# A change to a kernel

A Trainium2 kernel in Tile for eight cores. Each change is traced through the code before it is run; then its result is given, and at the end why.

## The inputs

From the reference program:

~~~python
kernel_name = 'mk_decoder_preln_d1_seqx_r4_ea51df'
~~~

The reference program's inputs, by name, type and shape, before any split over the cores:

~~~text
x: bfloat16 [4, 1024, 256]
ctx_1024: bfloat16 [4, 64, 256]
L0_attn_W_qkv: bfloat16 [256, 768]
L0_attn_b_qkv: bfloat16 [768]
L0_attn_W_out: bfloat16 [256, 256]
L0_attn_b_out: bfloat16 [256]
L0_xattn_Wq: bfloat16 [256, 256]
L0_xattn_bq: bfloat16 [256]
L0_xattn_Wk: bfloat16 [256, 256]
L0_xattn_bk: bfloat16 [256]
L0_xattn_Wv: bfloat16 [256, 256]
L0_xattn_bv: bfloat16 [256]
L0_xattn_Wo: bfloat16 [256, 256]
L0_xattn_bo: bfloat16 [256]
L0_ffn_W_fc: bfloat16 [1024, 256]
L0_ffn_ln_w: bfloat16 [1024]
L0_ffn_ln_b: bfloat16 [1024]
L0_ffn_W_proj: bfloat16 [256, 1024]
~~~

## The kernel

This version passes the check below. Lines that stand in the diff are not repeated here, as marked.

~~~python
import numpy as np
import concourse.bass as bass
from concourse import mybir
F32 = mybir.dt.float32
BF16 = mybir.dt.bfloat16
ACTF = mybir.ActivationFunctionType
ALU = mybir.AluOpType
AXX = mybir.AxisListType.X
P = 128
E = 256
H = 16
# ... lines 12 to 21 stand in the diff
    base = arm.logical - arm.logical % 8
    src = logical_to_physical_core_id(base + src_rank, arm.node_id_4)
    dst = logical_to_physical_core_id(base + dst_rank, arm.node_id_4)
    pa = PhysicalAddress.from_phys(dst, node_id=arm.node_id_4)
    return pa.pnc, pa.rid, get_dma_mask_from_physical(src, dst)
def kernel(tc, ins, outs):
    from contextlib import ExitStack
    with ExitStack() as st:
        build(tc, ins, outs[0], st)
def build(tc, ins, out, st):
    nc = tc.nc
    V, A, T, G = nc.vector, nc.scalar, nc.tensor, nc.gpsimd
    cpool = st.enter_context(tc.tile_pool(name="const", bufs=1))
    wpool = st.enter_context(tc.tile_pool(name="work", bufs=2))
    ppool = st.enter_context(tc.tile_pool(name="probs", bufs=8))
    psS = st.enter_context(tc.tile_pool(name="psS", bufs=2, space=bass.MemoryType.PSUM))
    psO = st.enter_context(tc.tile_pool(name="psO", bufs=1, space=bass.MemoryType.PSUM))
    psX = st.enter_context(tc.tile_pool(name="psX", bufs=1, space=bass.MemoryType.PSUM))
    psM = st.enter_context(tc.tile_pool(name="psM", bufs=2, space=bass.MemoryType.PSUM))
    def misc(shape, dt=F32):
        return psM.tile(shape, dt, name="misc")
    def bigp(shape):
        return psS.tile(shape, F32, name="S")
# ... lines 45 to 75 stand in the diff
    V.memset(mhalf[:], -0.5)
    ones_row = const([1, P], BF16, "ones_row")
    V.memset(ones_row[:], 1.0)
    ones_b = const([P, P], BF16, "ones_b")
# ... lines 80 to 91 stand in the diff
        ve = wpool.tile([P, n], F32, name="ln_ve")
        V.tensor_scalar(ve[:], var, LN_EPS, None, ALU.add)
# ... lines 94 to 183 stand in the diff
        tp = misc([P, 2, E], BF16)
        for o in range(2):
            for k in range(2):
                T.transpose(tp[:, k, o * P:(o + 1) * P], src[:, o, k * P:(k + 1) * P], ident)
        V.tensor_copy(dst[:], tp[:])
        return dst
    def prep_x():
        lr = const([P, 2, P], BF16, "lr")
        sc = const([P, 2], F32, "bsc")
        V.tensor_scalar(sc[:], cols[:, 0:2], 1.0 / 16.0, None, ALU.mult)
        for k in range(2):
            V.tensor_scalar(lr[:, k, :], ones_b[:], sc[:, k:k + 1], None, ALU.mult)
        yield
        bp = misc([P, E])
        for k in range(2):
            T.matmul(bp[:], lhsT=lr[:, k, :], rhs=wout[:, k, :], start=(k == 0), stop=False)
        T.matmul(bp[:], lhsT=ones_row[:], rhs=rows[:, 1, :], start=False, stop=True)
        b1 = const([P, E], F32, "b1")
        V.tensor_copy(b1[:], bp[:])
        W["b1"] = b1
        yield
        ctxT = const([P, 2, 2, 64], BF16, "ctxT")
        ctp = misc([P, 2, 64], BF16)
        for k in range(2):
            T.transpose(ctp[:, k, :], ctxt[:, k * P:(k + 1) * P], cst[0:64, 0:64])
        V.tensor_copy(ctxT[:], ctp[:].unsqueeze(2).to_broadcast([P, 2, 2, 64]))
        yield
        wkT = transpose_w(wk2, "wkT")
        yield
        K2m = const([P, 2, 8, 64], BF16, "K2m")
        k2 = misc([P, 2, 64])
        for c in range(2):
            for k in range(2):
                T.matmul(k2[:, c, :], lhsT=wkT[:, k, c * P:(c + 1) * P], rhs=ctxT[:, k, 0, :],
                         start=(k == 0), stop=(k == 1))
        k2s = const([P, 2, 64], BF16, "k2s")
        V.tensor_copy(k2s[:], k2[:])
        for c in range(2):
            V.tensor_tensor(K2m[:, c], k2s[:, c, :].unsqueeze(1).to_broadcast([P, 8, 64]),
                            cst[:, 128:136].unsqueeze(2).to_broadcast([P, 8, 64]), ALU.mult)
        yield
        W["A"] = const([P, 2, 2, 512], BF16, "A2")
        for c in range(2):
            for k in range(2):
                ap = misc([P, 512])
                T.matmul(ap[:], lhsT=wq2[:, c, k * P:(k + 1) * P], rhs=K2m[:, c].rearrange("p h m -> p (h m)"),
                         start=True, stop=True)
                V.tensor_copy(W["A"][:, k, c, :], ap[:])
                yield
        cb = misc([P, 8])
        for pr in range(8):
            c, g = pr // 4, pr % 4
            T.matmul(cb[:, pr:pr + 1], lhsT=K2m[:, c, 2 * g:2 * g + 2, :], rhs=cols[:, 4 + c:5 + c],
                     start=True, stop=True)
        ecb = const([P, 8], F32, "ecb")
        A.activation(ecb[:], cb[:], ACTF.Exp, scale=0.25)
        yield
        wvT = transpose_w(wv2, "wvT")
        yield
        v2 = misc([P, E])
        for k in range(2):
            T.matmul(v2[:], lhsT=ctxT[:, k, :, :], rhs=wvT[:, k, :], start=(k == 0), stop=(k == 1))
        v2v = v2[:].rearrange("p (pr two d) -> p pr two d", two=2, d=16)
        for i in range(2):
            hs = slice(64 * i, 64 * i + 64)
            V.tensor_tensor(V2x[hs, :, i, 0:16], v2v[hs, :, i, :],
                            ecb[hs].unsqueeze(2).to_broadcast([64, 8, 16]), ALU.mult)
            V.tensor_copy(V2x[hs, :, i, 16:17], ecb[hs].unsqueeze(2))
        yield
        W["woT"] = transpose_w(wo2, "woT")
        yield
        bp = misc([1, E])
        for k in range(2):
            T.matmul(bp[:], lhsT=cols[:, 2 + k:3 + k], rhs=W["woT"][:, k, :], start=(k == 0), stop=False)
        T.matmul(bp[:], lhsT=ones_row[0:1, 0:1], rhs=rows[:, 2, :], start=False, stop=True)
        W["b2"] = const([1, E], BF16, "b2")
        V.tensor_copy(W["b2"][:], bp[:])
# ... lines 261 to 368 stand in the diff
        V.reciprocal(r[:], Ov[:, :, 16])
        ao = wpool.tile([P, E], BF16, name="ao")
        V.tensor_tensor(ao[:].rearrange("p (h d) -> p h d", d=16), Ov[:, :, 0:16],
                        r[:].unsqueeze(2).to_broadcast([P, H, D]), ALU.mult)
        return ao
    def evac(dst, src, tail):
        if tail:
            A.activation(dst, src, ACTF.Copy)
        else:
            V.tensor_copy(dst, src)
    def transpose_act(src, name, tail):
        tp = misc([P, 2, P], BF16)
        for k in range(2):
            T.transpose(tp[:, k, :], src[:, k * P:(k + 1) * P], ident)
        dst = wpool.tile([P, 2, P], BF16, name=name)
        evac(dst[:], tp[:], tail)
        return dst
    def ln_stats(src):
        bs = wpool.tile([P, 6], F32, name="c_bs")
        mv = wpool.tile([P, 2], F32, name="c_mv")
        V.bn_stats(bs[:], src)
        V.bn_aggr(mv[:], bs[:])
        return mv, rstd_pool(mv[:, 1:2], 1)
    def ln_norm(src, mv, rs):
        xn = wpool.tile([P, E], BF16, name="c_xn")
        V.tensor_scalar(xn[:], src, mv[:, 0:1], rs[:], ALU.subtract, ALU.mult)
        return xn
    xn3T = [const([P, 2, P], BF16, f"xn3T{b}") for b in range(4)]
    x2c = [const([P, E], F32, f"x2c{b}") for b in range(4)]
    yout = [const([P, E], BF16, f"yout{b}") for b in range(4)]
    def chain(b, O):
        tail = b == 3
        ao = normalise(O)
        while "xb" not in W:
            yield
        X = psX.tile([P, E], F32, name="X")
        T.matmul(X[:], lhsT=ident, rhs=xb[:, b, :], start=True, stop=False, skip_group_check=True)
        yield
        aoT = transpose_act(ao, "aoT", tail)
        yield
        for k in range(2):
            T.matmul(X[:], lhsT=aoT[:, k, :], rhs=wout[:, k, :], start=False, stop=(k == 1), skip_group_check=True)
        mv, rs = ln_stats(X[:])
        yield
        xn = ln_norm(X[:], mv, rs)
        while "A" not in W:
            yield
        yield
        xn2T = transpose_act(xn, "xn2T", tail)
        yield
        while "b2" not in W:
            yield
        W["x", b] = (xn2T, X)
        while ("O2", b) not in W:
            yield
        yield
        O2 = W["O2", b]
        ao2 = normalise(O2)
        yield
        ao2T = transpose_act(ao2, "ao2T", False)
        yield
        for k in range(2):
            T.matmul(X[:], lhsT=ao2T[:, k, :], rhs=W["woT"][:, k, :], start=False, stop=(k == 1),
# ... lines 432 to 442 stand in the diff
            T.transpose(tp[:, k, :], xn3[:, k * P:(k + 1) * P], ident)
# ... lines 444 to 449 stand in the diff
        S = bigp([P, 8, P])
        for pr in range(8):
            c, g = pr // 4, pr % 4
            for k in range(2):
                T.matmul(S[:, pr, :], lhsT=W["A"][:, k, c, g * P:(g + 1) * P], rhs=xn2T[:, k, :],
                         start=(k == 0), stop=(k == 1))
        T.matmul(X[:], lhsT=ones_row[:], rhs=W["b2"][:], start=False, stop=False, skip_group_check=True)
        Stile["x", b] = S
    def x_exp(b):
        pt = wpool.tile([P, 8, P], BF16, name="pt2")
        A.activation(pt[:], Stile.pop(("x", b))[:], ACTF.Exp, scale=0.25)
        return pt
    def x_PV(b, pt):
        O2 = misc([P, 512])
        for pr in range(8):
            T.matmul(O2[:, pr * 34:(pr + 1) * 34], lhsT=pt[:, pr, :], rhs=V2x[:, pr, :, :],
                     start=(pr == 0), stop=True, skip_group_check=True)
        W["O2", b] = O2
    def ffn(b):
        Gt = wpool.tile([P, 8, P], BF16, name="G")
        G2 = wpool.tile([P, 8, P], BF16, name="G2")
        S = bigp([P, 8, P])
        for hf in range(2):
# ... lines 473 to 479 stand in the diff
        yield
        for hf in range(2):
            hs = slice(hf * 4, hf * 4 + 4)
# ... lines 483 to 489 stand in the diff
                     skip_group_check=True)
        yield
        sm = wpool.tile([P, 3], F32, name="sm")
        V.tensor_scalar(sm[:], y[:, 256:259], 1.0 / HID, None, ALU.mult)
        var = wpool.tile([P, 1], F32, name="var")
        V.scalar_tensor_tensor(var[:], sm[:, 0:1], sm[:, 1:2], sm[:, 2:3], ALU.mult, ALU.add)
# ... lines 496 to 501 stand in the diff
    every = [const([P, 8, E], BF16, f"every{b}") for b in range(4)]
    ov = out[:, :, :].flatten_outer_dims().rearrange("(r p t) d -> p r t d", r=8, t=4)
    def send(cc, blocks, sem):
        for arm in tc.SwitchCoreId([mybir.EngineType.Pool, mybir.EngineType.SP], n=128):
            r = arm.logical % 8
            pid, rid, mask = peer(arm, r, 0)
            for b in blocks:
                cc.remote_dma(every[b][:, r, :], yout[b][:], remote_sem=cc.sems[sem],
                              pid=pid, routing_id=rid, dma_engine_mask=mask)
            if r == 0:
                n = len(blocks) * sum(bin(peer(arm, s, 0)[2]).count("1") for s in range(8))
# ... lines 513 to 526 stand in the diff
        pt = ppool.tile([P, 8, P], BF16, name="pt")
# ... lines 528 to 540 stand in the diff
            next(g)
            return True
        except StopIteration:
            return False
    class Lane:
        def __init__(self):
            self.q = []
        def add(self, g):
            self.q.append(g)
        def pump(self, n):
            while self.q and n > 0:
                if step(self.q[0]):
                    n -= 1
                else:
                    self.q.pop(0)
        def run(self):
            while self.q:
                self.pump(1)
    def qmasks(u):
        for c in range(2):
# ... lines 561 to 618 stand in the diff
                if i >= 16 and i % 16 == 9:
                    stream.append(("x", i // 16 - 1))
            stream.append(("x", 3))
            def j_S(job):
                if job[0] == "t":
                    emit_S(job[1])
                else:
                    while job not in W:
                        la.pump(1)
                    x_S(job[1])
            fs = [ffn(b) for b in range(3)]
            for n, job in enumerate(stream):
                i = job[1]
                is_t = job[0] == "t"
                pt = emit_exp(i) if is_t else x_exp(i)
                if job == ("t", 63):
                    emit_PV(i, pt)
                    la.run()
                    c3 = chain(3, Ob[3])
# ... lines 638 to 643 stand in the diff
                if n + 2 < len(stream) and stream[n + 2] != ("x", 3):
                    j_S(stream[n + 2])
                if is_t:
                    emit_PV(i, pt)
                else:
                    x_PV(i, pt)
                if not is_t:
                    continue
                b = i // 16
# ... lines 653 to 662 stand in the diff
            step(c3)
            step(fs[0])
            step(c3)
            step(fs[0])
            step(fs[2])
            step(c3)
            step(fs[1])
            while step(c3):
                pass
            f3 = ffn(3)
            step(f3)
# ... lines 674 to 680 stand in the diff
~~~

## The check

Each version is built for the chip and then run in the instruction-level simulator with its race detector on. The run must end, and the outputs must be finite and agree with the reference within bounds. A version can fail by a data race, a semaphore race, a deadlock, NaN or inf, wrong values, a read of memory that it has not written, or a refusal by the build. The simulator fills memory that was never written with NaN and refuses most reads of bytes that still belong to an earlier tile. Tile gives a tile its slot at its first write; tiles of one tag take their slots in the order in which the code first writes them, while other ready work may be reordered; a deadlock over slots is found when the kernel is built.

## Change 1, to the kernel above

~~~diff
--- before.py
+++ after.py
@@ -12,10 +12,15 @@
 D = 16
 HID = 1024
 LN_EPS = 1e-5
+ALL8 = ("core_a", "core_b", "hbm")
 def input_shard_spec():
     return {
-        "x": (("core_a", "core_b"), None, None),
+        "x": (("core_a", "core_b"), "hbm", None),
         "ctx_1024": (("core_a", "core_b"), None, None),
+        "L0_ffn_W_fc": (ALL8, None),
+        "L0_ffn_W_proj": (None, ALL8),
+        "L0_ffn_ln_w": (ALL8,),
+        "L0_ffn_ln_b": (ALL8,),
     }
 def peer(arm, src_rank, dst_rank):
     from concourse.libnrt import PhysicalAddress, get_dma_mask_from_physical, logical_to_physical_core_id
@@ -45,31 +50,28 @@
     def const(shape, dt, name):
         return cpool.tile(shape, dt, name=name)
     A.preload_act_table_set("natural_log_exp_and_others")
-    x = ins["x"][0]
-    xv = x.rearrange("(s p t) d -> p s t d", s=2, t=4)
-    xu = [const([P, 2, E], BF16, f"xu{u}") for u in range(4)]
-    hm = np.zeros((P, 128 + 8 + 4), np.float32)
+    xv = ins["x"][0].rearrange("(p t) d -> p t d", t=4)
+    xt = [const([P, n, E], BF16, f"xt{i}") for i, n in enumerate((1, 1, 2))]
+    xs = [xt[0][:, 0, :], xt[1][:, 0, :], xt[2][:, 0, :], xt[2][:, 1, :]]
+    hm = np.zeros((P, 136), np.float32)
     hm[:, :128] = np.eye(P)
     for p in range(P):
         hm[p, 128 + p // 16] = 1.0
-        hm[p, 136 + (p % 64) // 16] = 1.0
     import ml_dtypes
     cst_d = nc.inline_tensor(hm.astype(ml_dtypes.bfloat16), name="cst_d")
-    cst = const([P, 140], BF16, "cst")
+    cst = const([P, 136], BF16, "cst")
     ident = cst[:, 0:128]
     wq = ins["L0_attn_W_qkv"][:, :].rearrange("(k p) n -> p k n", p=P)
     wqkv = [const([P, 2, E], BF16, f"wqkv{i}") for i in range(3)]
-    nc.sync.dma_start(out=xu[0][:], in_=xv[:, :, 0, :])
+    rows = const([1, 3, E], BF16, "rows")
+    nc.sync.dma_start(out=xt[0][:], in_=xv[:, 0:1, :])
     A.dma_start(out=wqkv[0][:], in_=wq[:, :, 0:256])
     nc.sync.dma_start(out=cst[:], in_=cst_d[:, :])
+    A.dma_start(out=rows[:, 0, :], in_=ins["L0_attn_b_qkv"][0:256].unsqueeze(0))
+    nc.sync.dma_start(out=xt[1][:], in_=xv[:, 1:2, :])
     A.dma_start(out=wqkv[1][:], in_=wq[:, :, 256:512])
-    rows = const([1, 3, E], BF16, "rows")
-    A.dma_start(out=rows[:, 0, :], in_=ins["L0_attn_b_qkv"][0:256].unsqueeze(0))
+    nc.sync.dma_start(out=xt[2][:], in_=xv[:, 2:4, :])
     nc.sync.dma_start(out=wqkv[2][:], in_=wq[:, :, 512:768])
-    for u in range(1, 4):
-        nc.sync.dma_start(out=xu[u][:], in_=xv[:, :, u, :])
-    half_pe = T.partition_id() % 2
-    half_sp = nc.sync.partition_id() % 2
     epsc = const([P, 1], F32, "epsc")
     V.memset(epsc[:], LN_EPS)
     mhalf = const([P, 2], F32, "mhalf")
@@ -80,12 +82,15 @@
     V.memset(ones_b[:], 1.0)
     ones_f = const([P, P], F32, "ones_f")
     V.memset(ones_f[:], 1.0)
-    Vx = [const([P, 2, H, 17], BF16, f"Vx{u}") for u in range(4)]
-    for u in range(4):
-        V.memset(Vx[u][:, :, :, 16:17], 16.0)
+    KV = [const([P, 2, 528], BF16, f"KV{g}") for g in range(4)]
+    for g in range(2):
+        V.memset(KV[g][:, :, 256:528].rearrange("p s (h e) -> p s h e", e=17)[:, :, :, 16:17], 16.0)
+    def Kap(t, c):
+        return KV[t // 2][:, t % 2, c * P:(c + 1) * P]
+    def Vap(t):
+        return KV[t // 2][:, t % 2, 256:528].rearrange("p (h e) -> p h e", e=17)
     mask8 = const([P, 8, P], BF16, "mask8")
-    KT = [const([P, 2, E], BF16, f"KT{u}") for u in range(4)]
-    xnT = [const([P, 2, 2, P], BF16, f"xnT{u}") for u in range(4)]
+    xnT = [const([P, 2, P], BF16, f"xnT{u}") for u in range(4)]
     Qm = [const([P, 2, 8, P], BF16, f"Qm{u}") for u in range(4)]
     QT = [const([P, 2, P], BF16, f"QT{u}") for u in range(4)]
     def rstd_pool(var, n):
@@ -94,90 +99,73 @@
         rs = wpool.tile([P, n], F32, name="ln_rs")
         G.tensor_tensor(rs[:], ve[:], mhalf[:, :n], ALU.pow)
         return rs
-    def unit_stats(u):
-        mv = wpool.tile([P, 2, 2], F32, name="u_mv")
-        for s in range(2):
-            bs = wpool.tile([P, 6], F32, name="u_bs")
-            V.bn_stats(bs[:], xu[u][:, s, :])
-            V.bn_aggr(mv[:, s, :], bs[:])
-        return mv
-    def unit_norm(u, mv, rs):
-        xn = wpool.tile([P, 2, E], BF16, name="u_xn")
-        for s in range(2):
-            V.tensor_scalar(xn[:, s, :], xu[u][:, s, :], mv[:, s, 0:1], rs[:, s:s + 1], ALU.subtract, ALU.mult)
+    def stats(t, mv):
+        bs = wpool.tile([P, 6], F32, name="u_bs")
+        V.bn_stats(bs[:], xs[t])
+        V.bn_aggr(mv, bs[:])
+    def rstd_act(mv, n):
+        lg = wpool.tile([P, n], F32, name="u_lg")
+        A.activation(lg[:], mv, ACTF.Ln, bias=epsc[:])
+        rs = wpool.tile([P, n], F32, name="u_rs")
+        A.activation(rs[:], lg[:], ACTF.Exp, scale=-0.5)
+        return rs
+    def unit_norm(t, mean, rs):
+        xn = wpool.tile([P, E], BF16, name="u_xn")
+        V.tensor_scalar(xn[:], xs[t], mean, rs, ALU.subtract, ALU.mult)
         return xn
-    def unit_T(xn, k):
+    def unit_T(t, xn):
         tp = misc([P, 2, P], BF16)
-        for s in range(2):
-            T.transpose(tp[:, s, :], xn[:, s, k * P:(k + 1) * P], ident)
-        return tp
-    def unit_q(u, q):
+        for k in range(2):
+            T.transpose(tp[:, k, :], xn[:, k * P:(k + 1) * P], ident)
+        V.tensor_copy(xnT[t][:], tp[:])
+    def unit_q_bias(q):
+        for c in range(2):
+            T.matmul(q[:, c * P:(c + 1) * P], lhsT=rows[0:1, 0, c * P:(c + 1) * P], rhs=ones_row[:],
+                     start=(c == 0), stop=False, skip_group_check=True)
+    def unit_q(t, q):
         for c in range(2):
             for k in range(2):
-                T.matmul(q[:, c * P:(c + 1) * P], lhsT=wqkv[0][:, k, c * P:(c + 1) * P],
-                         rhs=xnT[u][:, k, bass.ds(half_pe, 1), :], start=(k == 0), stop=False)
-            T.matmul(q[:, c * P:(c + 1) * P], lhsT=rows[0:1, 0, c * P:(c + 1) * P], rhs=ones_row[:],
-                     start=False, stop=True)
-    def unit_k(u, kk, c):
-        for k in range(2):
-            T.matmul(kk[:, c * 256:(c + 1) * 256], lhsT=wqkv[1][:, k, c * P:(c + 1) * P],
-                     rhs=xnT[u][:, k].rearrange("p s q -> p (s q)"), start=(k == 0), stop=(k == 1))
-    def unit_v(u):
-        v = misc([P, 2, E])
-        for s in range(2):
+                T.matmul(q[:, c * P:(c + 1) * P], lhsT=wqkv[0][:, k, c * P:(c + 1) * P], rhs=xnT[t][:, k, :],
+                         start=False, stop=(k == 1), skip_group_check=True)
+    def unit_k(t, kk):
+        for c in range(2):
             for k in range(2):
-                T.matmul(v[:, s, :], lhsT=xnT[u][:, k, s, :], rhs=wqkv[2][:, k, :], start=(k == 0), stop=(k == 1))
-        V.tensor_copy(Vx[u][:, :, :, 0:16], v[:].rearrange("p s (h d) -> p s h d", d=16))
+                T.matmul(kk[:, c * P:(c + 1) * P], lhsT=wqkv[1][:, k, c * P:(c + 1) * P], rhs=xnT[t][:, k, :],
+                         start=(k == 0), stop=(k == 1))
+    def unit_v(t):
+        v = misc([P, E])
+        for k in range(2):
+            T.matmul(v[:], lhsT=xnT[t][:, k, :], rhs=wqkv[2][:, k, :], start=(k == 0), stop=(k == 1))
+        V.tensor_copy(Vap(t)[:, :, 0:16], v[:].rearrange("p (h d) -> p h d", d=16))
     def qmask(u, c, j):
         hs = slice(j * 4, j * 4 + 4)
         V.tensor_tensor(Qm[u][:, c, hs, :], QT[u][:, c, :].unsqueeze(1).to_broadcast([P, 4, P]),
                         mask8[:, hs, :], ALU.mult)
-    def unit(u, mv):
-        rs = rstd_pool(mv[:, :, 1], 2)
-        yield
-        xn = unit_norm(u, mv, rs)
-        yield
-        for k in range(2):
-            tp = unit_T(xn, k)
-            V.tensor_copy(xnT[u][:, k], tp[:])
-        yield
-        kk = misc([P, 512])
-        for c in range(2):
-            unit_k(u, kk, c)
-        V.tensor_copy(KT[u][:].rearrange("p c q -> p (c q)"), kk[:])
-        yield
-        unit_v(u)
-        yield
-        q = misc([P, 256])
-        unit_q(u, q[:])
-        V.tensor_copy(QT[u][:].rearrange("p c q -> p (c q)"), q[:])
-        yield
     def load_w(name):
         t = const([P, 2, E], BF16, "w_" + name)
         nc.sync.dma_start(out=t[:], in_=ins[name][:, :].rearrange("(k p) n -> p k n", p=P))
         return t
+    fcs = const([P, E], BF16, "fcs")
+    nc.sync.dma_start(out=fcs[:], in_=ins["L0_ffn_W_fc"][:, :])
+    pjs = const([P, 2, P], BF16, "pjs")
+    nc.sync.dma_start(out=pjs[:], in_=ins["L0_ffn_W_proj"][:, :].rearrange("(k p) h -> p k h", p=P))
+    wout = load_w("L0_attn_W_out")
     ctxt = const([64, E], BF16, "ctxt")
     nc.sync.dma_start(out=ctxt[:], in_=ins["ctx_1024"][0])
     wk2 = load_w("L0_xattn_Wk")
+    wq2 = load_w("L0_xattn_Wq")
     wv2 = load_w("L0_xattn_Wv")
-    wout = load_w("L0_attn_W_out")
-    xres = const([P, 4, E], BF16, "xres")
-    nc.sync.dma_start(out=xres[:], in_=xv[:, bass.ds(half_sp, 1), :, :])
-    wq2 = load_w("L0_xattn_Wq")
     wo2 = load_w("L0_xattn_Wo")
-    wfc = const([P, 8, E], BF16, "wfc")
-    nc.sync.dma_start(out=wfc[:], in_=ins["L0_ffn_W_fc"][:, :].rearrange("(p t) d -> p t d", t=8))
-    wpj = const([P, 2, HID], BF16, "wpj")
-    nc.sync.dma_start(out=wpj[:], in_=ins["L0_ffn_W_proj"][:, :].rearrange("(k p) n -> p k n", p=P))
     cols = const([P, 6], BF16, "cols")
+    lnwb = const([P, 2], BF16, "lnwb")
     G.dma_start(out=cols[:, 0:2], in_=ins["L0_attn_b_qkv"][512:768].rearrange("(c p) -> p c", p=P))
-    G.dma_start(out=cols[:, 2:4], in_=ins["L0_xattn_bv"][:].rearrange("(c p) -> p c", p=P))
-    G.dma_start(out=cols[:, 4:6], in_=ins["L0_xattn_bq"][:].rearrange("(c p) -> p c", p=P))
     G.dma_start(out=rows[:, 1, :], in_=ins["L0_attn_b_out"][:].unsqueeze(0))
-    G.dma_start(out=rows[:, 2, :], in_=ins["L0_xattn_bo"][:].unsqueeze(0))
-    lnwb = const([P, 2, 8], BF16, "lnwb")
-    G.dma_start(out=lnwb[:, 0, :], in_=ins["L0_ffn_ln_w"][:].rearrange("(p t) -> p t", t=8))
-    G.dma_start(out=lnwb[:, 1, :], in_=ins["L0_ffn_ln_b"][:].rearrange("(p t) -> p t", t=8))
+    G.dma_start(out=lnwb[:, 0:1], in_=ins["L0_ffn_ln_w"][:].unsqueeze(1))
+    G.dma_start(out=lnwb[:, 1:2], in_=ins["L0_ffn_ln_b"][:].unsqueeze(1))
+    def late_loads():
+        G.dma_start(out=cols[:, 2:4], in_=ins["L0_xattn_bv"][:].rearrange("(c p) -> p c", p=P))
+        G.dma_start(out=cols[:, 4:6], in_=ins["L0_xattn_bq"][:].rearrange("(c p) -> p c", p=P))
+        G.dma_start(out=rows[:, 2, :], in_=ins["L0_xattn_bo"][:].unsqueeze(0))
     W = {}
     def transpose_w(src, name):
         dst = const([P, 2, E], BF16, name)
@@ -261,108 +249,74 @@
         yield
     V2x = const([P, 8, 2, 17], BF16, "V2x")
     xb = const([P, 4, E], BF16, "xb")
-    lnwf = const([P, 8], F32, "lnwf")
-    asum = const([P, 2, 4], F32, "asum")
-    tern = [const([P, 2048], BF16, f"tern{i}") for i in range(2)]
-    flat = [w[:].rearrange("p a b -> p (a b)") for w in (wfc, wpj)]
-    wpT0 = const([P, 8, E], BF16, "wpT0")
-    wpT = const([P, 8, 258], BF16, "wpT")
+    asum = const([P, 2], F32, "asum")
+    gall = const([P, 8, 2], F32, "gall")
+    wsh = const([P, 770], BF16, "wsh")
+    wts = const([P, 8, 770], BF16, "wts")
+    lnwf = const([P, 2], F32, "lnwf")
     def prep_pool():
         G.memset(V2x[:], 0.0)
-        G.memset(wpT[:, :, 256:257], 1.0)
-        G.memset(wpT[:, :, 257:258], -1.0)
-        G.tensor_copy(lnwf[:], lnwb[:, 0, :])
+        G.memset(wsh[:, 512:513], 1.0)
+        G.memset(wsh[:, 513:514], -1.0)
+        G.tensor_copy(lnwf[:], lnwb[:])
         yield
         while "b1" not in W:
             yield
         for t in range(4):
-            G.tensor_tensor(xb[:, t, :], xres[:, t, :], W["b1"][:], ALU.add)
+            G.tensor_tensor(xb[:, t, :], xs[t], W["b1"][:], ALU.add)
             yield
         W["xb"] = 1
-        while "thr" not in W:
-            yield
-        thr = W["thr"]
-        for wi in range(2):
-            for j in range(4):
-                js = slice(j * 512, (j + 1) * 512)
-                ta = wpool.tile([P, 512], BF16, name="ta")
-                tb = wpool.tile([P, 512], BF16, name="tb")
-                G.tensor_scalar(ta[:], flat[wi][:, js], thr[:, wi, 1:2], 1.0, ALU.is_ge, ALU.subtract)
-                G.tensor_scalar(tb[:], flat[wi][:, js], thr[:, wi, 0:1], None, ALU.is_gt)
-                G.tensor_tensor(tern[wi][:, js], tb[:], ta[:], ALU.add)
-                W["tern", wi, j] = 1
-                yield
-        while "wpT0" not in W:
-            yield
-        for t in range(8):
-            G.tensor_scalar(wpT[:, t, 0:256], wpT0[:, t, :], lnwf[:, t:t + 1], None, ALU.mult)
-            yield
-        W["wpT"] = 1
-    def prep_f():
-        for wi in range(2):
-            for j in range(4):
-                V.tensor_reduce(asum[:, wi, j:j + 1], flat[wi][:, j * 512:(j + 1) * 512], AXX, ALU.add,
-                                apply_absolute_value=True)
-                yield
-        asum2 = const([P, 2], F32, "asum2")
-        V.tensor_reduce(asum2[:], asum[:], AXX, ALU.add)
+    def prep_f(cc):
+        V.tensor_reduce(asum[:, 0:1], fcs[:], AXX, ALU.add, apply_absolute_value=True)
+        V.tensor_reduce(asum[:, 1:2], pjs[:].rearrange("p a b -> p (a b)"), AXX, ALU.add, apply_absolute_value=True)
+        cc.remote_dma_broadcast_einops(gall[:].rearrange("p r w -> p r w"), asum[:], remote_sem=cc.sems[2],
+                                       repeat="R p f -> S p R f")
+        cc.wait_inc(cc.sems[2], 16, acquire=[gall[:]])
+        for _ in range(14):
+            yield
+        gsum = const([P, 2], F32, "gsum")
+        V.tensor_reduce(gsum[:], gall[:].rearrange("p r w -> p w r"), AXX, ALU.add)
         yield
         gm = misc([P, 2])
-        T.matmul(gm[:], lhsT=ones_f[:], rhs=asum2[:], start=True, stop=True)
+        T.matmul(gm[:], lhsT=ones_f[:], rhs=gsum[:], start=True, stop=True)
         thr = const([P, 2, 2], F32, "thr")
         V.tensor_scalar(thr[:, :, 0], gm[:], 1.0 / (HID * E), 1e-6, ALU.mult, ALU.add)
         V.tensor_scalar(thr[:, :, 1], thr[:, :, 0], -0.5, None, ALU.mult)
         V.tensor_scalar(thr[:, :, 0], thr[:, :, 0], 0.5, None, ALU.mult)
-        W["thr"] = thr
-        yield
-        W["wfT"] = const([P, 2, 8, P], BF16, "wfT")
-        for tt in range(2):
-            while ("tern", 0, 2 * tt + 1) not in W:
-                yield
-            yield
+        yield
+        tern = []
+        for wi, w in enumerate((fcs[:], pjs[:].rearrange("p a b -> p (a b)"))):
+            ta = const([P, E], BF16, f"ta{wi}")
+            tb = const([P, E], BF16, f"tb{wi}")
+            V.tensor_scalar(ta[:], w, thr[:, wi, 1:2], 1.0, ALU.is_ge, ALU.subtract)
+            V.tensor_scalar(tb[:], w, thr[:, wi, 0:1], None, ALU.is_gt)
+            V.tensor_tensor(tb[:], tb[:], ta[:], ALU.add)
+            tern.append(tb)
+            yield
+        yield
+        tp = misc([P, 2, 2, P], BF16)
+        for wi in range(2):
             for k in range(2):
-                tp = misc([P, 4, P], BF16)
-                for t in range(4):
-                    o = (tt * 4 + t) * 256 + k * P
-                    T.transpose(tp[:, t, :], tern[0][:, o:o + P], ident)
-                V.tensor_copy(W["wfT"][:, k, tt * 4:tt * 4 + 4], tp[:])
-                yield
-        tpjv = tern[1][:].rearrange("p (k hp t) -> p k hp t", k=2, t=8)
-        for k in range(2):
-            while ("tern", 1, 2 * k + 1) not in W:
-                yield
-            yield
-            for tt in range(2):
-                tp = misc([P, 4, P], BF16)
-                for t in range(4):
-                    T.transpose(tp[:, t, :], tpjv[:, k, :, tt * 4 + t], ident)
-                V.tensor_copy(wpT0[:, tt * 4:tt * 4 + 4, k * P:(k + 1) * P], tp[:])
-                yield
-        W["wpT0"] = 1
-        c0 = misc([1, E])
-        for t in range(8):
-            T.matmul(c0[:], lhsT=lnwb[:, 1, t:t + 1], rhs=wpT0[:, t, :], start=(t == 0), stop=(t == 7))
-            if t == 3:
-                yield
-        c0row = const([1, E], BF16, "c0row")
-        V.tensor_copy(c0row[:], c0[:])
-        yield
-        c0r = misc([P, E])
-        T.matmul(c0r[:], lhsT=ones_row[:], rhs=c0row[:], start=True, stop=True)
-        c0f = const([P, E], F32, "c0f")
-        V.tensor_copy(c0f[:], c0r[:])
-        W["c0"] = c0f
-        yield
-        while "wpT" not in W:
-            yield
-        cs = misc([P, E])
-        for t in range(8):
-            T.matmul(cs[:], lhsT=ones_b[:], rhs=wpT[:, t, 0:256], start=(t == 0), stop=(t == 7))
-            if t == 3:
-                yield
-        W["cs"] = const([P, E], F32, "csf")
-        V.tensor_copy(W["cs"][:], cs[:])
-        yield
+                T.transpose(tp[:, wi, k, :], tern[wi][:, k * P:(k + 1) * P], ident)
+        V.tensor_copy(wsh[:, 0:256], tp[:, 0])
+        wp0 = const([P, E], BF16, "wp0")
+        V.tensor_copy(wp0[:], tp[:, 1])
+        yield
+        G.tensor_scalar(wsh[:, 256:512], wp0[:], lnwf[:, 0:1], None, ALU.mult)
+        G.tensor_scalar(wsh[:, 514:770], wp0[:], lnwf[:, 1:2], None, ALU.mult)
+        cc.remote_dma_broadcast_einops(wts[:], wsh[:], remote_sem=cc.sems[3], repeat="R p f -> S p R f")
+        cc.wait_inc(cc.sems[3], 16, acquire=[wts[:]])
+        for _ in range(24):
+            yield
+        for nm, o in (("cs", 256), ("c0", 514)):
+            cs = misc([P, E])
+            for t in range(8):
+                T.matmul(cs[:], lhsT=ones_b[:], rhs=wts[:, t, o:o + 256], start=(t == 0), stop=(t == 7))
+                if t % 2 == 1:
+                    yield
+            W[nm] = const([P, E], F32, nm + "f")
+            V.tensor_copy(W[nm][:], cs[:])
+            yield
     def normalise(O):
         Ov = O[:, 0:272].rearrange("p (h e) -> p h e", e=17)
         r = wpool.tile([P, H], F32, name="rl")
@@ -432,11 +386,9 @@
                      skip_group_check=True)
         mv, rs = ln_stats(X[:])
         yield
-        while "c0" not in W:
-            yield
         xn3 = ln_norm(X[:], mv, rs)
         if not tail:
-            V.tensor_tensor(x2c[b][:], X[:], W["c0"][:], ALU.add)
+            V.tensor_copy(x2c[b][:], X[:])
         yield
         tp = misc([P, 2, P], BF16)
         for k in range(2):
@@ -444,6 +396,8 @@
         V.tensor_copy(xn3T[b][:], tp[:])
         if tail:
             V.tensor_tensor(x2c[b][:], X[:], W["c0"][:], ALU.add)
+        else:
+            W["x2", b] = 1
         yield
     def x_S(b):
         xn2T, X = W["x", b]
@@ -473,7 +427,7 @@
             for i in range(4):
                 t = hf * 4 + i
                 for k in range(2):
-                    T.matmul(S[:, t, :], lhsT=W["wfT"][:, k, t, :], rhs=xn3T[b][:, k, :],
+                    T.matmul(S[:, t, :], lhsT=wts[:, t, k * P:(k + 1) * P], rhs=xn3T[b][:, k, :],
                              start=(k == 0), stop=(k == 1))
             hs = slice(hf * 4, hf * 4 + 4)
             A.activation(Gt[:, hs, :], S[:, hs, :], ACTF.Gelu)
@@ -483,7 +437,7 @@
             V.tensor_tensor(G2[:, hs, :], Gt[:, hs, :], Gt[:, hs, :], ALU.mult)
         y = misc([P, 259])
         for t in range(8):
-            T.matmul(y[:, 0:258], lhsT=Gt[:, t, :], rhs=wpT[:, t, :], start=(t == 0), stop=(t == 7),
+            T.matmul(y[:, 0:258], lhsT=Gt[:, t, :], rhs=wts[:, t, 256:514], start=(t == 0), stop=(t == 7),
                      skip_group_check=True)
         for t in range(8):
             T.matmul(y[:, 258:259], lhsT=G2[:, t, :], rhs=ones_b[:, 0:1], start=False, stop=(t == 7),
@@ -496,6 +450,8 @@
         rs = rstd_pool(var[:], 1)
         tt = wpool.tile([P, E], F32, name="tt")
         V.scalar_tensor_tensor(tt[:], W["cs"][:], sm[:, 1:2], y[:, 0:256], ALU.mult, ALU.add)
+        if b < 3:
+            G.tensor_tensor(x2c[b][:], x2c[b][:], W["c0"][:], ALU.add)
         yield
         V.scalar_tensor_tensor(yout[b][:], tt[:], rs[:], x2c[b][:], ALU.mult, ALU.add)
         yield
@@ -513,14 +469,14 @@
                 cc.wait_inc(cc.sems[sem], n, acquire=[every[b][:] for b in blocks])
                 for b in blocks:
                     nc.sync.dma_start(out=ov[:, :, b, :], in_=every[b][:])
-    tiles = [(b, u, s, c) for b in range(4) for u in range(4) for s in range(2) for c in range(2)]
+    tiles = [(b, kb, c) for b in range(4) for kb in range(8) for c in range(2)]
     Stile = {}
     Ob = {}
     def emit_S(i):
-        b, u, s, c = tiles[i]
+        b, kb, c = tiles[i]
         S = bigp([P, 2, 512])
         for g in range(2):
-            T.matmul(S[:, g, :], lhsT=KT[u][:, c, s * P:(s + 1) * P],
+            T.matmul(S[:, g, :], lhsT=Kap(kb, c),
                      rhs=Qm[b][:, c, 4 * g:4 * g + 4].rearrange("p h q -> p (h q)"), start=True, stop=True)
         Stile[i] = S
     def emit_exp(i):
@@ -528,13 +484,13 @@
         A.activation(pt[:].rearrange("p h q -> p (h q)"), Stile.pop(i)[:].rearrange("p g n -> p (g n)"), ACTF.Exp)
         return pt
     def emit_PV(i, pt):
-        b, u, s, c = tiles[i]
+        b, kb, c = tiles[i]
         if b not in Ob:
             Ob[b] = psO.tile([P, 512], F32, name="O")
         first, last = i % 16 == 0, i % 16 >= 14
         for j in range(8):
             h = c * 8 + j
-            T.matmul(Ob[b][:, h * 17:h * 17 + 17], lhsT=pt[:, j, :], rhs=Vx[u][:, s, h, :],
+            T.matmul(Ob[b][:, h * 17:h * 17 + 17], lhsT=pt[:, j, :], rhs=Vap(kb)[:, h, :],
                      start=(first and j == 0), stop=last, skip_group_check=True)
     def step(g):
         try:
@@ -561,58 +517,88 @@
             for j in range(2):
                 qmask(u, c, j)
             yield
+    def qpart(t):
+        q = misc([P, E])
+        unit_q_bias(q)
+        unit_q(t, q)
+        V.tensor_copy(QT[t][:].rearrange("p c q -> p (c q)"), q[:])
+    def kpart(t):
+        kk = misc([P, E])
+        unit_k(t, kk)
+        V.tensor_copy(KV[t // 2][:, t % 2, 0:256], kk[:])
     def startup():
-        mv0 = unit_stats(0)
-        lg = wpool.tile([P, 2], F32, name="u_lg")
-        A.activation(lg[:], mv0[:, :, 1], ACTF.Ln, bias=epsc[:])
-        rs = wpool.tile([P, 2], F32, name="u_rs")
-        A.activation(rs[:], lg[:], ACTF.Exp, scale=-0.5)
+        mv = const([P, 4, 2], F32, "mv")
+        stats(0, mv[:, 0, :])
+        rs0 = rstd_act(mv[:, 0, 1:2], 1)
         V.tensor_copy(mask8[:, 0:4], cst[:, 128:132].unsqueeze(2).to_broadcast([P, 4, P]))
-        xn0 = unit_norm(0, mv0, rs)
+        xn0 = unit_norm(0, mv[:, 0, 0:1], rs0[:])
+        stats(1, mv[:, 1, :])
+        rs1 = rstd_act(mv[:, 1, 1:2], 1)
+        q = misc([P, E])
+        unit_q_bias(q)
+        unit_T(0, xn0)
         V.tensor_copy(mask8[:, 4:8], cst[:, 132:136].unsqueeze(2).to_broadcast([P, 4, P]))
-        for k in range(2):
-            tp = unit_T(xn0, k)
-            if k == 0:
-                A.activation(xnT[0][:, k], tp[:], ACTF.Copy)
-            else:
-                V.tensor_copy(xnT[0][:, k], tp[:])
-        mv1 = unit_stats(1)
-        sa = bigp([P, 2, 512])
-        q = misc([P, 256])
-        unit_q(0, q[:])
+        unit_q(0, q)
         A.activation(QT[0][:].rearrange("p c q -> p (c q)"), q[:], ACTF.Copy)
-        for c in range(2):
-            kk = sa[:, c, 0:512]
-            unit_k(0, kk, 0) if c == 0 else None
-            if c == 1:
-                for k in range(2):
-                    T.matmul(sa[:, 1, 0:256], lhsT=wqkv[1][:, k, P:2 * P],
-                             rhs=xnT[0][:, k].rearrange("p s q -> p (s q)"), start=(k == 0), stop=(k == 1))
-            A.activation(KT[0][:, c, :], sa[:, c, 0:256], ACTF.Copy)
-            for j in range(2):
-                qmask(0, c, j)
-        u1 = unit(1, mv1)
-        step(u1)
+        kk = misc([P, E])
+        unit_k(0, kk)
+        A.activation(KV[0][:, 0, 0:256], kk[:], ACTF.Copy)
+        qmask(0, 0, 0)
+        qmask(0, 0, 1)
+        xn1 = unit_norm(1, mv[:, 1, 0:1], rs1[:])
+        qmask(0, 1, 0)
+        qmask(0, 1, 1)
         emit_S(0)
-        step(u1)
+        unit_T(1, xn1)
         emit_S(1)
+        stats(2, mv[:, 2, :])
+        stats(3, mv[:, 3, :])
+        rs = rstd_pool(mv[:, 2:4, 1], 2)
+        kk = misc([P, E])
+        unit_k(1, kk)
+        V.tensor_copy(KV[0][:, 1, 0:256], kk[:])
         unit_v(0)
-        return u1
+        return mv, rs
+    def units(cc, mv, rs):
+        xn2 = unit_norm(2, mv[:, 2, 0:1], rs[:, 0:1])
+        unit_v(1)
+        xn3 = unit_norm(3, mv[:, 3, 0:1], rs[:, 1:2])
+        pair_send(cc, 0)
+        yield
+        unit_T(2, xn2)
+        kpart(2)
+        yield
+        unit_T(3, xn3)
+        yield
+        kpart(3)
+        yield
+        unit_v(2)
+        unit_v(3)
+        yield
+        pair_send(cc, 1)
+        late_loads()
+        for t in (1, 2, 3):
+            qpart(t)
+            yield
+    def pair_send(cc, g):
+        for arm in tc.SwitchCoreId([ENG.Pool], n=128):
+            r = arm.logical % 8
+            pid, rid, mask = peer(arm, r, r ^ 1)
+            cc.remote_dma(KV[2 + g][:].rearrange("p s n -> p (s n)"), KV[g][:].rearrange("p s n -> p (s n)"),
+                          remote_sem=cc.sems[g], pid=pid, routing_id=rid, dma_engine_mask=mask)
+            cc.wait_inc(cc.sems[g], bin(peer(arm, r ^ 1, r)[2]).count("1"), acquire=[KV[2 + g][:]])
     ENG = mybir.EngineType
-    with tc.collective(replica_groups=[list(range(8))], shared_outs=[e[:] for e in every], sems=2) as cc:
+    shared = [KV[2], KV[3], gall, wts] + every
+    with tc.collective(replica_groups=[list(range(8))], shared_outs=[e[:] for e in shared], sems=6) as cc:
         with tc.manual_schedule(engines={ENG.PE, ENG.Activation, ENG.DVE, ENG.Pool}):
             la, lb, lp = Lane(), Lane(), Lane()
-            la.add(startup())
-            lp.add(prep_pool())
-            lb.add(prep_x())
-            lb.add(prep_f())
-            def unit_late(u):
-                mv = unit_stats(u)
-                yield from unit(u, mv)
-            for u in (2, 3):
-                la.add(unit_late(u))
+            mv, rs = startup()
+            la.add(units(cc, mv, rs))
             for u in (1, 2, 3):
                 la.add(qmasks(u))
+            lp.add(prep_pool())
+            pf = prep_f(cc)
+            lb.add(prep_x())
             stream = []
             for i in range(64):
                 stream.append(("t", i))
@@ -638,6 +624,8 @@
                     la.add(c3)
                     lb.run()
                     lp.run()
+                    while step(pf):
+                        pass
                     j_S(("x", 3))
                     step(fs[0])
                     continue
@@ -653,10 +641,13 @@
                 if i % 16 == 15:
                     la.run()
                     la.add(chain(b, Ob[b]))
-                la.pump(2 if b == 0 else 1)
-                if i >= 2:
-                    lb.pump(2 if b == 1 else 1)
-                lp.pump(1)
+                la.pump(1)
+                if i >= 8:
+                    lb.pump(1)
+                if i >= 9:
+                    step(pf)
+                if i >= 6:
+                    lp.pump(1)
             step(c3)
             step(fs[1])
             step(fs[0])
@@ -674,7 +665,7 @@
             for f in fs:
                 while step(f):
                     pass
-            send(cc, [0, 1, 2], 0)
+            send(cc, [0, 1, 2], 4)
             while step(f3):
                 pass
-            send(cc, [3], 1)
+            send(cc, [3], 5)
~~~

### Trace

1. The hunks in order.
- Spec hunk: `x` is also split over `"hbm"`, `W_fc`, `W_proj`, `ln_w` and `ln_b` are split over all eight cores, and `ctx_1024` stays as it was.
- Load hunk: `xu` becomes `xt`/`xs`, `cst` shrinks from 140 to 136 columns, `rows` moves up, and `half_pe`/`half_sp` go.
- Constants hunk: `Vx` and `KT` merge into `KV[0..3]`, each `[P, 2, 528]`. `Kap` reads columns 0:256 of a slot and `Vap` reads 256:528. `xnT` becomes `[P, 2, P]`.
- Unit hunk: per-tile helpers replace `unit`, FFN weight shards `fcs` and `pjs` are loaded, and three loads go into `late_loads`.
- Prep hunk: `prep_f` takes `cc`, broadcasts `asum` to `gall` on semaphore 2 and `wsh` to `wts` on semaphore 3.
- Chain and ffn hunks: `c0` is added later for b < 3, and weights are read from `wts`.
- Tiles hunk: `tiles` is now `(b, kb, c)`, and S and PV use `Kap` and `Vap`.
- Startup hunk: `startup` is a plain function, followed by `units`, `pair_send` and new lanes, with six semaphores and longer `shared_outs`.
- Loop hunks: pump rates change, `pf` is drained at t 63, and `send` uses semaphores 4 and 5.

2. Shapes of the shards. With the sequence split in two, `x` is 512 by 256, and `"(p t) d -> p t d", t=4` gives 128 partitions. `W_fc` gives 128 rows of 256, which fits `fcs`. `W_proj` gives 256 by 128, which fits `pjs`. The output view `(r p t)` with r=8 and t=4 matches the row order of a core. `cst` is now read only up to column 136, by `K2m` through `cst[:, 128:136]`. These close.

3. The query bank. Does `start=(c == 0), stop=False` lose the second half? The first bias matmul clears the bits of the whole bank. The c=1 matmul finds clear bits and overwrites, and `unit_q` then adds with `start=False`. The Trainium skill's PSUM page describes exactly this idiom of one `first_mm` per bank with disjoint columns. It closes.

4. Startup writes. `unit_k(0)` and `unit_k(1)` fill columns 0:256 of both slots of `KV[0]`. `unit_v(0)` fills V of tile 0. V of tiles 1, 2 and 3 is left to `units`. The memset over `range(2)` writes only column 16 of each 17-wide head group of `KV[0]` and `KV[1]`.

5. `units` in segments between yields:
- segment 0: `unit_norm(2)`, `unit_v(1)`, `unit_norm(3)`, `pair_send(cc, 0)`;
- segment 1: `unit_T(2, xn2)`, `kpart(2)`;
- segment 2: `unit_T(3, xn3)`;
- segment 3: `kpart(3)`;
- segment 4: `unit_v(2)`, `unit_v(3)`;
- segment 5: `pair_send(cc, 1)`, `late_loads()`, `qpart(1)`, with the other two `qpart` calls after it.

6. Does every K and V exist before its reader is written? The stream begins with t 0, 1, 2 and so on, since x jobs need `i >= 16`. Trip n runs `emit_exp(n)`, then `j_S(stream[n + 2])`, then `emit_PV(n)`, and last `la.pump(1)`, which runs one segment.
- n=0: S(2) reads K of kb 1, written in startup; PV(0) reads V of kb 0; then segment 0.
- n=1: S(3), PV(1); then segment 1.
- n=2: S(4) reads K of kb 2, written in segment 1; PV(2) reads V of kb 1, written in segment 0; then segment 2.
- n=3: S(5), PV(3); then segment 3.
- n=4: S(6) reads K of kb 3, written in segment 3. PV(4) has `tiles[4] = (0, 2, 0)`, so it reads `Vap(2)`, which is `KV[1][:, 0, 256:528]`. Segment 4, holding `unit_v(2)`, runs only at the end of this trip.

K holds; V of tile 2 does not. PV(4) is written ahead of the V copy.

7. Is there another pump that could advance `la` first? `j_S` pumps `la` only for an x job, in `while job not in W`. `la.run()` occurs at `i % 16 == 15` and at t 63. `startup()` is called directly and pumps nothing. So four segments, 0 to 3, have run when `emit_PV(4, pt)` is issued.

8. What does that matmul see? `rhs=Vap(kb)[:, h, :]` takes 17 columns per head. Column 16 holds 16.0 from the memset; columns 0 to 15 have no earlier writer. `kpart(2)` writes only 0:256 of that slot. Dependencies follow the order in which accesses are written, and the block is under `tc.manual_schedule` with PE and DVE listed, so the later `unit_v(2)` copy becomes a write after that read and cannot supply it. `KV[1]` has its slot already through the memset, so the build has an earlier writer of the tile to accept. The read returns the NaN fill, on all heads 0 to 7 of c=0.

9. Could later tiles repeat it? PV(5) at n=5 comes after segment 4 and reads real data. Only heads 0 to 7 of block 0 are hit, but `Ob[0]` accumulates PV(4) into their bank columns, so NaN would stay to `normalise` and the output.

10. Remote KV. S(8) for kb 4 is emitted at n=6, after `pair_send(0)` at n=0 with its `acquire=[KV[2][:]]`. kb 6 is first read by S(12) at n=10, after `pair_send(1)` at n=5. The sent `KV[0]` is complete, since `unit_v(1)` stands before the send. The ordering in the code is sound.

11. FFN exchange. `gall` is acquired before `gsum`, and `wts` before `cs` and `c0`. `pf` is drained at t 63 before the first `step(fs[0])`, so `W["cs"]` and `W["c0"]` exist. `wsh` is 256+256+2+256 = 770 columns, all written. Whether 16 is the right count for the broadcast waits depends on builder behaviour not printed; the Trainium skill does not say how that helper counts.

12. Late loads. `cols[:, 2:6]` and `rows[:, 2, :]` are loaded in segment 5 at n=5, while `lb` starts at i=8, so their readers come later.

13. Weighing. The early PV(4) is fixed by the emission order and holds on every schedule, during the fifth trip and before any FFN broadcast. The broadcast counts are only possible faults and come later. The forecast is a read of V bytes of tile 2 that were never written; NaN in block 0 would be its consequence, so the read itself is ranked first.

Verdict before the run: it reads memory that it has not written, or goes out of bounds (chance of passing: 6 in 100).

### Result

The version read memory that it had not written, or went out of bounds.

~~~text
concourse.bass_interp.WorkerFailure: Worker process crashed during simulation: 1 (exit code 1), 2 (exit code 1), 3 (exit code 1), 4 (exit code 1), 5 (exit code 1), 6 (exit code 1), 7 (exit code 1), 8 (exit code 1)
Worker 1 raised RuntimeError: Attempt to read data for sbuf tensor KV1_143 (id: 20) accessed memory that's partially uninitialized
(The other workers' errors are in this exception's `raised`, and on stderr.)
~~~

## Trying a fix

Step 6 already found this: `KV1_143`, partially uninitialized on all eight workers, is `KV[1]`, whose slot 0 the fifth trip reads through `Vap(2)`. The repair must write `unit_v(2)` no later than segment 3; tile 3 is first read two trips later, so `unit_v(3)` can stay.

~~~diff
--- before.py
+++ after.py
@@ -572,6 +572,6 @@
         yield
         kpart(3)
-        yield
         unit_v(2)
+        yield
         unit_v(3)
         yield
~~~

Segment 3 ends trip 3, so the V copy precedes PV(4) and PV(5); segment 4 still precedes PV(6), and `pair_send(cc, 1)` still follows both copies. The moved `misc` tile is evacuated inside its segment, so it adds no long-lived PSUM slot. The semaphore totals fit: eight senders adding 2 give 16. Remaining risk lies in the exchanges and the interleaved `misc` tiles of `cs` and `c0`, which the failed run never reached. Chance of passing: 77 in 100.

The patched version passed the check.

The run confirms that `unit_v(2)` in segment 3 precedes its readers. It cures the fault, and none of the change is undone. It was not run on a chip. Two readings go too far: the message prints only `Worker 1 raised RuntimeError`, not the error on "all eight workers", and `pair_send(cc, 0)` is emitted on trip 0, so nothing shows that the exchanges were "never reached".

## Why change 1 failed

A reader emitted ahead of its writer gets no data from it; the code's emission order decides this. Before the change, `la.pump(2 if b == 0 else 1)` protected these lines: with two steps of `u1` already taken in `startup`, it ran unit 1's V step on trip 1, before PV(4). On a chip the failing order would feed PV(4) whatever bytes those columns held (not run).

The trace in hindsight. The forecast was right. Step 6 decided it, by running trips n=0 to 4 and setting PV(4) against segment 4; step 7 closed off any other pump of `la`.

Step 8 says "The read returns the NaN fill"; the simulator raised RuntimeError at the read, so no NaN reached `Ob[0]`.

Step 11 left open whether 16 is the right count. That is settled by the tools' source: a `repeat=` push adds 2 from each of eight senders, 16 in all. The patched version keeps both waits of 16 and passes, so this was no fault. The recounts of steps 5, 6, 10 and 12 agree with the code.

To carry over. When generator work is re-cut into segments and the pump rate changes, list for each trip which segments have run and compare that with the first matmul that reads each buffer half, checking V separately from K.
